# A change to a kernel

A Trainium2 kernel in raw Bass. Each change is traced through the code before it is run; then its result is given, and at the end why.

## The inputs

From the reference program:

~~~python
kernel_name = 'mk_decoder_postln_d2_seqx_r4_7a6aaf'
~~~

The reference program's inputs, by name, type and shape:

~~~text
x: float32 [8, 256, 256]
ctx_1024: float32 [8, 256, 256]
itok_BxSx64_0_2047: int32 [8, 256, 64]
mask_SxS_bc0: bool [256, 256]
L0_attn_w_qkv: float32 [768, 256]
L0_attn_w_o: float32 [256, 256]
L0_xattn_Wq: float32 [256, 256]
L0_xattn_Wk: float32 [256, 256]
L0_xattn_Wv: float32 [256, 256]
L0_xattn_hist_W: float32 [256, 512]
L0_xattn_hist_b: float32 [512]
L0_xattn_hist_ln_g: float32 [512]
L0_xattn_hist_ln_b: float32 [512]
L0_xattn_ctx_W1: float32 [512, 128]
L0_xattn_ctx_b1: float32 [128]
L0_xattn_ctx_W2: float32 [128, 1]
L0_xattn_ctx_b2: float32 [1]
L0_xattn_kg_W1: float32 [512, 256]
L0_xattn_kg_b1: float32 [256]
L0_xattn_kg_ln_g: float32 [256]
L0_xattn_kg_ln_b: float32 [256]
L0_xattn_kg_W2: float32 [256, 144]
L0_xattn_kg_b2: float32 [144]
L0_xattn_proj_W: float32 [256, 256]
L0_xattn_proj_b: float32 [256]
L0_ffn_norm1_w: float32 [256]
L0_ffn_norm2_w: float32 [256]
L0_ffn_Wq: float32 [256, 256]
L0_ffn_Wdkv: float32 [128, 256]
L0_ffn_Wuk: float32 [256, 128]
L0_ffn_Wuv: float32 [256, 128]
L0_ffn_Wo: float32 [256, 256]
L0_ffn_ln_g: float32 [128]
L0_ffn_ln_b: float32 [128]
L0_ffn_gate_w: float32 [4, 256]
L0_ffn_gate_b: float32 [4]
L0_ffn_W1: float32 [4, 1024, 256]
L0_ffn_b1: float32 [4, 1024]
L0_ffn_W2: float32 [4, 256, 1024]
L0_ffn_b2: float32 [4, 256]
L1_attn_qkv_w: float32 [768, 256]
L1_attn_qkv_b: float32 [768]
L1_attn_w1w: float32 [64, 256]
L1_attn_w2w: float32 [64, 256]
L1_attn_r1w: float32 [64, 256]
L1_attn_r2w: float32 [64, 256]
L1_attn_memv_w: float32 [256, 256]
L1_attn_memv_b: float32 [256]
L1_attn_memg_w: float32 [16, 256]
L1_attn_memg_b: float32 [16]
L1_attn_mem_scale: float32 [16]
L1_attn_iter_mix: float32 []
L1_attn_out_w: float32 [256, 256]
L1_attn_out_b: float32 [256]
L1_attn_decay_logits: float32 [16]
L1_xattn_W_q: float32 [256, 256]
L1_xattn_W_kv_down: float32 [128, 256]
L1_xattn_W_kv_up: float32 [512, 128]
L1_xattn_W_out: float32 [256, 256]
L1_ffn_W_Q: float32 [256, 256]
L1_ffn_W_K: float32 [256, 256]
L1_ffn_W_O: float32 [256, 256]
L1_ffn_W_inv: float32 [256, 256]
L1_ffn_V_fwd: float32 [8, 256, 64]
L1_ffn_W_fwd: float32 [8, 256, 64]
L1_ffn_U_fwd: float32 [8, 256, 64]
L1_ffn_b_fwd: float32 [8, 256]
L1_ffn_V_inv: float32 [8, 256, 64]
L1_ffn_W_inv_exp: float32 [8, 256, 64]
L1_ffn_U_inv: float32 [8, 256, 64]
L1_ffn_b_inv: float32 [8, 256]
L1_ffn_router_w1: float32 [256, 256]
L1_ffn_router_b1: float32 [256]
L1_ffn_router_w2: float32 [8, 256]
L1_ffn_router_b2: float32 [8]
L1_ffn_alpha_bi: float32 []
L1_ffn_expert_bias: float32 [8]
~~~

## The kernel

This version passes the check below. Parts that the changes do not touch are left out, as marked.

~~~python
from contextlib import ExitStack
from dataclasses import dataclass
import numpy as np
import concourse.bass as bass
from concourse import mybir
F32 = mybir.dt.float32
BF16 = mybir.dt.bfloat16
I32 = mybir.dt.int32
ALU = mybir.AluOpType
ACT = mybir.ActivationFunctionType
AX = mybir.AxisListType
P = 128
B, T, D = 8, 256, 256
TT = T // P
KT = D // P
H, HD = 16, 16
# ... lines 17 to 23 left out
NEG = -1.0e30
LN_EPS = 1e-5
# ... lines 26 to 45 left out
HIST_AT, HIST_N = offsets(HIST)
LAY0_AT, LAY0_N = offsets(LAY0)
LAY1_AT, LAY1_N = offsets(LAY1)
CONST_AT, CONST_N = offsets(CONST)
class Steps:
    def __init__(self, eng, own):
        self.eng, self.own, self.count, self.open = eng, own, {}, {}
    def post(self, ins, sem=None):
        sem = self.own if sem is None else sem
        n = self.count.get(sem.name, 0) + 1
        self.count[sem.name] = n
        ins.then_inc(sem, 1)
        self.open[sem.name] = (sem, n)
        return ins
    def settle(self):
        for sem, n in self.open.values():
            self.eng.wait_ge(sem, n)
        self.open = {}
class Ring:
    def __init__(self, banks, full, free):
        self.banks, self.full, self.free, self.filled, self.taken = banks, full, free, 0, 0
    def claim(self, pe):
        i, n = self.filled % len(self.banks), self.filled // len(self.banks)
        if n:
            pe.wait_ge(self.free[i], n)
        return self.banks[i]
    def fill(self, ins):
        ins.then_inc(self.full[self.filled % len(self.banks)], 1)
        self.filled += 1
    def moved(self, pe):
        for i in range(len(self.banks)):
            n = (self.filled - i + len(self.banks) - 1) // len(self.banks)
            if n:
                pe.wait_ge(self.free[i], n)
    def take(self, eng):
        i = self.taken % len(self.banks)
        eng.wait_ge(self.full[i], self.taken // len(self.banks) + 1)
        return self.banks[i]
    def release(self, steps, ins):
        steps.post(ins, self.free[self.taken % len(self.banks)])
        self.taken += 1
# ... lines 87 to 94 left out
def decoder(nc, x, ctxT, itok, hist, lay0, lay1, const, negm, feat, gate_d, kern_d, x4_d, q_d, k_d, out):
    with ExitStack() as ctx:
# ... lines 97 to 99 left out
        def S(name):
            if name not in names:
                names[name] = ctx.enter_context(nc.semaphore(name))
            return names[name]
        SC = ctx.enter_context(nc.psum_tensor("SC", [P, 512], F32))
        SM = [ctx.enter_context(nc.psum_tensor(f"SM{i}", [P, 512], F32)) for i in range(2)]
        PT = [ctx.enter_context(nc.psum_tensor(f"PT{i}", [P, 512], F32)) for i in range(2)]
        OA = ctx.enter_context(nc.psum_tensor("OA", [P, 512], F32))
        PJ = [ctx.enter_context(nc.psum_tensor(f"PJ{i}", [P, 512], F32)) for i in range(2)]
        oa_free = S("oa_free")
        qkv_full, qkv_free = [S(f"qkv_full{i}") for i in range(3)], [S(f"qkv_free{i}") for i in range(3)]
        pj_full, pj_free = [S(f"pj_full{i}") for i in range(3)], [S(f"pj_free{i}") for i in range(3)]
        arena = sb("arena", [P, max(LAY0_N, LAY1_N + 9700, HIST_N)])
        const_sb = sb("const_sb", [P, CONST_N])
        KB = sb("KB", [P, B * 144])
        kcols = sb("kcols", [P, KT, B * 9])
        HIST0 = arena.shape[1] - HIST_N
        def hist_w(name):
            a, n = HIST_AT[name]
            return arena[:, HIST0 + a:HIST0 + a + n]
# ... lines 120 to 125 left out
        def c(name):
            a, n = CONST_AT[name]
            return const_sb[:, a:a + n]
        def k3(ap, k):
            return ap.rearrange("p (k n) -> p k n", k=k)
        ident = c("ident")
        identb = sb("identb", [P, P], BF16)
        notmask = sb("notmask", [P, TT, T])
        masks = sb("masks", [P, 2, TT, T], BF16)
        ones = sb("ones", [P, T])
        OUT = sb("OUT", [P, TT, D])
        Xin = sb("Xin", [P, TT, D])
        X = sb("X", [P, TT, D])
        X2 = sb("X2", [P, TT, D])
        Y = sb("Y", [P, TT, D])
        Z = sb("Z", [P, TT, D])
        XT = sb("XT", [P, KT, T + 1])
        YT = sb("YT", [P, KT, T])
        CT = sb("CT", [P, KT, T])
        VS = sb("VS", [P, TT, H, 32])
        PRS = sb("PRS", [P, 8 * TT * T])
        QF = sb("QF", [P, KT, T + 2])
        KF = sb("KF", [P, KT, T + 2])
        mask_in = OUT[:].bitcast(I32)
        PR = [PRS[:, i * 512:(i + 1) * 512].rearrange("p (t n) -> p t n", t=TT) for i in range(4)]
        PS = [PRS[:, 2048 + i * 512:2560 + i * 512].rearrange("p (k n) -> p k n", k=2) for i in range(4)]
# ... lines 152 to 154 left out
        OT = sb("OT", [P, KT, T + 1])
# ... lines 156 to 158 left out
        AM = [sb(f"AM{i}", [P, TT, T + 2]) for i in range(2)]
# ... lines 160 to 165 left out
        small = sb("small", [P, 128])
        def norm(name):
            return Norm(sb("stats" + name, [P, TT, 6]), sb("mv" + name, [P, TT, 2]), sb("var" + name, [P, TT]),
                        sb("rstd" + name, [P, TT]), S("var_ready" + name), S("rstd_ready" + name))
        norm_a, norm_b = norm("_a"), norm("_b")
        stats, mv, var, rstd = norm_a.stats, norm_a.mv, norm_a.var, norm_a.rstd
        square = sb("square", [P, TT])
        rrms = sb("rrms", [P, TT])
        CC = sb("CC", [P, B, 4])
        big = sb("big", [P, H * (T + 2)])
# ... lines 176 to 179 left out
        QM = sb("QM", [P, 2, KT, T + 2])
        kcol = sb("kcol", [P, KT, 9])
        rT = sb("rT", [H, T])
        flag = sb("flag", [1, 1], I32)
# ... lines 184 to 186 left out
        parq = sb("parq", [P, 2])
        par1 = sb("par1", [P, 2])
# ... lines 189 to 202 left out
        def columns(pe, bank, w, actT, m0=0):
# ... lines 204 to 210 left out
        def two(bank, n=256):
            return bank[:, 0:2 * n].rearrange("p (a b) -> p a b", a=2)
# ... lines 213 to 221 left out
        def move(dve, st, ring, dst):
            bank = ring.take(dve)
            ring.release(st, dve.tensor_copy(dst, two(bank)))
        def tiles(src):
            return [src[:, t * D:(t + 1) * D] for t in range(TT)]
        def token_tiles(src):
            return [src[:, t, :] for t in range(TT)]
        def root_pool(pool, w, n):
            pool.wait_ge(w.var_ready, n)
            pool.tensor_tensor(w.rstd[:], w.var[:], c("half").broadcast_to([P, TT]), ALU.pow).then_inc(w.rstd_ready, 1)
        def moments(dve, st, w, src):
            for t in range(TT):
                st.post(dve.bn_stats(w.stats[:, t, :], src[t]))
            st.settle()
            for t in range(TT):
                st.post(dve.bn_aggr(w.mv[:, t, :], w.stats[:, t, :]))
            st.settle()
        def layernorm(dve, st, w, dst, src, n, flag=None):
            moments(dve, st, w, src)
            st.post(dve.tensor_scalar(w.var[:], w.mv[:, :, 1], 1.0, LN_EPS, ALU.mult, ALU.add), w.var_ready)
            dve.wait_ge(w.rstd_ready, n)
            for t in range(TT):
                st.post(dve.tensor_scalar(dst[t], src[t], w.mv[:, t, 0:1], w.rstd[:, t:t + 1],
                                          ALU.subtract, ALU.mult), flag)
# ... lines 246 to 297 left out
        ORDER = [8 * k + 2 * j + e for k in range(KT) for e in range(2) for j in range(4)]
# ... lines 299 to 310 left out
        def attention_pe(pe, mode, inst, KFd, between=None):
# ... lines 312 to 314 left out
            NB = len(banks)
# ... lines 316 to 334 left out
            def scores(i):
# ... lines 336 to 349 left out
                for s, h in pair:
# ... lines 351 to 357 left out
                    pe.matmul(bank[:, lo:hi], identb[:], flat(mask)[:, lo:hi], start=False, stop=True,
                              skip_group_check=True).then_inc(S("scores_ready"), 1)
# ... lines 360 to 392 left out
            def values(i):
# ... lines 394 to 396 left out
                for k in range(TT):
                    for d in range(2):
# ... lines 399 to 402 left out
                        src = PS[n % 4][:, 1, 0:P] if lo else PS[n % 4][:, k, :]
# ... lines 404 to 436 left out
        def attention_act(act, mode, inst):
            banks = score_banks(mode)
            NB = len(banks)
            base = inst * H
            lag = flip_lag(mode)
            def move_probs(s):
# ... lines 443 to 446 left out
                if causal_like(mode):
                    dst, src = PS[n % 4].rearrange("p k t -> p (k t)")[:, 0:3 * P], PT[n % 2][:, 0:3 * P]
                else:
                    dst, src = PS[n % 4], two(PT[n % 2])
                act.activation(dst, src, ACT.Copy).then_inc(S("probs_moved"), 1)
            def exponentials(s):
# ... lines 453 to 457 left out
                for t in range(TT):
                    r = region(mode, t)
                    cols = P if causal_like(mode) and t == 0 else T
                    dst, src = PR[n % 4][:, t, 0:cols], banks[s % NB][:, r * T:r * T + cols]
# ... lines 462 to 467 left out
            for i in range(attention_slots(mode)):
# ... lines 469 to 474 left out
                if i == attention_slots(mode) - 1:
                    act.wait_ge(S("values_done"), PAIRS * (inst + 1))
                    act.activation(YT[:], two(OA), ACT.Copy).then_inc(oa_free, 1)
# ... lines 478 to 483 left out
        def attention_dve(dve, st, mode, inst, counts=None, between=None):
            base = inst * H
            banks = score_banks(mode)
            NB = len(banks)
# ... lines 488 to 538 left out
        def clear_block():
            sems = list(names.values())
            with nc.Block() as block:
                @block.sync
                def _(sp):
                    for s in sems[0::5]:
                        sp.sem_clear(s)
                @block.scalar
                def _(act):
                    for s in sems[1::5]:
                        act.sem_clear(s)
                @block.vector
                def _(dve):
                    for s in sems[2::5]:
                        dve.sem_clear(s)
                @block.gpsimd
                def _(pool):
                    for s in sems[3::5]:
                        pool.sem_clear(s)
                @block.tensor
# ... lines 559 to 740 stand in the diff
                ring.fill(ins)
                ring.moved(pe)
                bank = ring.claim(pe)
# ... lines 744 to 750 stand in the diff
                                    KH.rearrange("h b n -> h (b n)"), start=True, stop=True)
                ring.fill(ins)
# ... lines 753 to 758 stand in the diff
                st.settle()
                st.post(dve.bn_stats(stats[0:B, 0, :], KP))
                st.settle()
# ... lines 762 to 773 stand in the diff
                ring.release(st, dve.tensor_tensor(K2, bank[0:B, 0:144], hist_w("kg_b2")[0:B, :], ALU.add))
                st.settle()
                st.post(dve.tensor_reduce(small[0:B, 16:32], K2v, AX.X, ALU.max))
# ... lines 777 to 782 stand in the diff
                st.post(dve.reciprocal(small[0:B, 48:64], small[0:B, 32:48]))
                st.settle()
# ... lines 785 to 819 stand in the diff
            return KB[:, 144 * b:144 * (b + 1)].rearrange("p (h a s) -> p h a s", h=H, a=3)
        HTv = [big[:, i * MT * T:(i + 1) * MT * T].rearrange("p (m t) -> p m t", m=MT) for i in range(2)]
# ... lines 822 to 830 left out
        def sequence_pe(pe, mode, i, ring, qkv):
# ... lines 832 to 859 left out
            W = k3(w0("xqkv"), 2)
# ... lines 861 to 886 left out
            add_rows(pe, SUM, YT, k3(w0("xproj"), 2)).then_inc(S("sum_ready"), 1)
# ... lines 888 to 924 left out
            add_rows(pe, SUM, YT, k3(w0("mo"), 2)).then_inc(S("sum_ready"), 1)
            yield
        def sequence_act(act, sa, mode, i, qkv, b):
# ... lines 928 to 953 left out
        def sequence_dve(dve, st, mode, i, ring, b):
# ... lines 955 to 1010 left out
            def prepare(slot):
# ... lines 1012 to 1017 stand in the diff
            yield from scale_dve(dve, st, ring, 2 * i)
# ... lines 1019 to 1061 left out
        def sequence_pool(pool, ps, mode, i, b):
# ... lines 1063 to 1094 left out
            def band_rows(s):
# ... lines 1096 to 1098 left out
                for a in range(3):
                    dst = band[s % 2] if a == 0 else btmp
# ... lines 1101 to 1115 left out
            pool.tensor_tensor(rrms[:], square[:], c("half").broadcast_to([P, TT]), ALU.pow).then_inc(S("rrms_ready"), 1)
            yield
            yield
            root_pool(pool, norm_a, 4 * i + 3)
            yield
# ... lines 1121 to 1129 stand in the diff
            bank = rd.claim(pe)
            for t in range(TT):
# ... lines 1132 to 1136 left out
            W = k3(w0("W1"), 2)
# ... lines 1138 to 1141 left out
            def down(e, j):
                if j == 0:
                    bank = rd.claim(pe)
                    pe.wait_ge(ru.free[0], 19 * i + 1 + 4 * (e + 1))
# ... lines 1146 to 1175 left out
            bank = rd.claim(pe)
            for k in range(KT):
# ... lines 1178 to 1186 stand in the diff
                bank = ru.take(act)
                for m in range(2):
                    col = e * MT + 2 * j + m
                    ins = act.activation(HTv[e % 2][:, 2 * j + m, :], bank[:, m * T:(m + 1) * T], ACT.Relu,
                                         bias=w0("b1")[:, col:col + 1])
# ... lines 1192 to 1264 left out
        def store_block(sp, i, b, ru_free, rd_free):
# ... lines 1266 to 1269 left out
                sp.dma_start(feat[b, m].rearrange("o q t -> (o q) t"),
                             FS[64 * (m % 2):64 * (m % 2) + 64, m // 2, :]).then_inc(S("feat_out"), 16)
# ... lines 1272 to 1277 stand in the diff
            ru = Ring([PJ[0]], [S("u_full")], [u_free])
            rd = Ring([PJ[1]], [S("d_full")], [d_free])
            n_seq = sequence_slots(mode)
            def stagger(sequence, mixture):
                alone(sequence(0), n_seq)
                for i in range(1, batches):
                    weave(sequence(i), n_seq, mixture(i - 1), MIXTURE_SLOTS)
                alone(mixture(batches - 1), MIXTURE_SLOTS)
# ... lines 1286 to 1291 stand in the diff
                        sp.dma_start(Xin[:], x_of(i + 1)).then_inc(S("x_in"), 16)
                    if i:
                        store_block(sp, i - 1, out_of(i - 1), u_free, d_free)
# ... lines 1295 to 1303 stand in the diff
                stagger(lambda i: sequence_dve(dve, sta, mode, i, ring, b_of(i)), lambda i: mixture_dve(dve, stb, i, rd))
            @block.gpsimd
            def _(pool):
                ps = Steps(pool, S("pool"))
                stagger(lambda i: sequence_pool(pool, ps, mode, i, b_of(i)), lambda i: mixture_pool(pool, i))
# ... lines 1309 to 1321 stand in the diff
                                    lambda i: x[bass.ds(b, 1)].rearrange("o p t d -> (o p) t d"),
# ... lines 1323 to 1325 left out
        with nc.Block() as block:
            @block.sync
            def _(sp):
                for i in range(B):
                    sp.dma_start(big[i * H:(i + 1) * H, 0:4096].rearrange("h (m n) -> h m n", m=4),
                                 feat[i + 1].rearrange("m (h c) t -> h m (c t)", h=H)).then_inc(S("feat_in"), 16)
                sp.dma_start(Z[:, 0, :], gate_d[1:B + 1].rearrange("b h t -> (b h) t")).then_inc(S("feat_in"), 16)
                sp.dma_start(arena[:, 0:LAY1_N], lay1).then_inc(S("lay1_in"), 16)
                sp.wait_ge(S("lay1_in"), 16)
            pl = big[:, 0:4096].rearrange("p (m c t) -> p m c t", m=4, c=4)
            free = arena[:, LAY1_N:LAY1_N + 7700]
# ... lines 1337 to 1351 left out
            def _(dve):
# ... lines 1353 to 1436 left out
                dve.wait_ge(pj_full[0], 1)
# ... lines 1438 to 1442 left out
            def _(act):
                act.wait_ge(S("feat_in"), 16 * (B + 1))
                act.activation(small[:, 8:9], c("decay"), ACT.Exp, scale=-1.0).then_inc(S("sig_exp"), 1)
                act.activation(small[:, 9:10], c("mix"), ACT.Exp, scale=-1.0).then_inc(S("sig_exp"), 1)
                act.activation(Z[:, 1, :], Z[:, 0, :], ACT.Identity, bias=c("memg_b")).then_inc(S("gate_biased"), 1)
                act.wait_ge(S("gate_biased"), 1)
                act.activation(Z[:, 0, :], Z[:, 1, :], ACT.Exp, scale=-1.0).then_inc(S("sig_exp"), 1)
# ... lines 1450 to 1452 left out
                act.activation(n2, n2, ACT.Exp, scale=-1.0).then_inc(S("score_exp"), 1)
            @block.tensor
            def _(pe):
# ... lines 1456 to 1487 left out
        def reader_pe(pe, i, ring, qkv):
# ... lines 1489 to 1493 left out
            W = k3(w1("qkv"), 2)
# ... lines 1495 to 1865 left out
            def stagger(reader, feed):
                alone(reader(0), READER_SLOTS)
                for i in range(1, B):
                    weave(reader(i), READER_SLOTS, feed(i - 1), FEED_SLOTS)
                alone(feed(B - 1), FEED_SLOTS)
# ... lines 1871 to 1893 left out
            def _(pe):
                stagger(lambda i: reader_pe(pe, i, ring, qkv), lambda i: feed_pe(pe, i, ru, rd, re))
            @block.vector
            def _(dve):
                sta, stb = Steps(dve, S("dve")), Steps(dve, S("dve_b"))
                sta.post(dve.tensor_copy(iotab, c("iota")))
                sta.settle()
                stagger(lambda i: reader_dve(dve, sta, i, ring), lambda i: feed_dve(dve, stb, i, rd, re, S("u_free")))
            @block.gpsimd
            def _(pool):
                stagger(lambda i: reader_pool(pool, i), lambda i: feed_pool(pool, i))
            @block.scalar
            def _(act):
                sa, sm = Steps(act, S("act")), Steps(act, S("act_b"))
                stagger(lambda i: reader_act(act, sa, i, qkv), lambda i: feed_act(act, sm, i, ru))
# ... lines 1909 to 1931 left out
    W = {"hist_W": chunks(a[p + "hist_W"]), "ctx_W1": chunks(a[p + "ctx_W1"]), "ctx_W2": a[p + "ctx_W2"],
         "ctx_b1": col(a[p + "ctx_b1"]), "kg_W1": chunks(a[p + "kg_W1"]), "kg_W2": chunks(a[p + "kg_W2"]),
         "hist_b": row(a[p + "hist_b"]), "hist_g": row(a[p + "hist_ln_g"]), "hist_lb": row(a[p + "hist_ln_b"]),
         "ctx_b2": row(a[p + "ctx_b2"]), "kg_b1": row(a[p + "kg_b1"]), "kg_g": row(a[p + "kg_ln_g"]),
         "kg_lb": row(a[p + "kg_ln_b"]), "kg_b2": row(a[p + "kg_b2"])}
# ... lines 1937 to 1988 left out
    head1 = np.zeros((128, 8), f32)
# ... lines 1990 to 2016 left out
    kern_d = nc.dram_tensor("kern_d", (B, 144), F32, kind="Internal").ap()
# ... lines 2018 to 2025 left out
~~~

## The check

Each version is built for the chip and then run in the instruction-level simulator with its race detector on. The run must end, and the outputs must be finite and agree with the reference within bounds. A version can fail by a data race, a semaphore race, a deadlock, NaN or inf, wrong values, a read of memory that it has not written, or a refusal by the build. The simulator fills memory that was never written with NaN and refuses most reads of bytes that still belong to an earlier tile.

## Change 1, to the kernel above

~~~diff
--- before.py
+++ after.py
@@ -559,182 +559,125 @@
                 def _(pe):
                     for s in sems[4::5]:
                         pe.sem_clear(s)
+        EARLY, LATE = LAY0_AT["W1"][0], LAY0_AT["w1w"][0]
+        HX = [PRS[:, n * 512:(n + 1) * 512].rearrange("p (k t) -> p k t", k=KT) for n in range(B)]
+        EH = [big[:, i * 512:(i + 1) * 512] for i in range(4)]
+        EHT = [big[:, 2048 + i * 1024:3072 + i * 1024].rearrange("p (k t) -> p k t", k=4) for i in range(2)]
+        EG = [arena[:, EARLY + n * 1024:EARLY + (n + 1) * 1024].rearrange("p (t f) -> p t f", t=TT) for n in range(B)]
+        A1 = [Y[:, i, :] for i in range(2)]
+        GROUPS = ((0, 5), (5, 8))
+        AWR = [Z[0:g1 - g0, i, :] for i, (g0, g1) in enumerate(GROUPS)]
+        AWS = [small[0:g1 - g0, 8 + 4 * i:12 + 4 * i] for i, (g0, g1) in enumerate(GROUPS)]
+        AWC = [small[:, 24 + 16 * i:24 + 16 * i + TT * (g1 - g0)].rearrange("p (t n) -> p t n", t=TT) for i, (g0, g1) in enumerate(GROUPS)]
+        W2P = small[:, 100:116]
+        KP = X2[0:B, 0, :]
+        KG = X2[0:B, 1, :]
+        KPT = YT[:, 0, 0:2 * B].rearrange("p (k b) -> p k b", k=2)
+        K2 = YT[0:B, 1, 0:144]
+        K2v = K2.rearrange("b (h n) -> b h n", n=9)
+        KH = YT[0:H, 0, 64:64 + 72].rearrange("h (b n) -> h b n", b=B)
+        PICK = Xin[0:B].rearrange("b t d -> b (t d)")
+        PICK2 = CT[0:B].rearrange("b t d -> b (t d)")
+        def pick(b):
+            src = PICK if b < 4 else PICK2
+            return src[:, b % 4 * P:(b % 4 + 1) * P]
         with nc.Block() as block:
+            hx = Ring([PJ[0], PJ[1], SM[0], SM[1]], [S(f"hx_full{i}") for i in range(4)], [S(f"hx_free{i}") for i in range(4)])
+            ht = Ring(PT, [S(f"ht_full{i}") for i in range(2)], [S(f"ht_free{i}") for i in range(2)])
+            a1 = Ring([OA], [S("a1_full")], [S("a1_free")])
+            ring = Ring(PJ, pj_full, pj_free)
             @block.sync
             def _(sp):
+                w = HIST_AT["ctx_W1"][0]
+                sp.dma_start(arena[:, HIST0:HIST0 + w], hist[:, 0:w]).then_inc(S("hist_w_in"), 16)
+                sp.dma_start(HX[0], ctxT[0]).then_inc(S("ctx_in0"), 16)
+                sp.dma_start(arena[:, HIST0 + w:HIST0 + HIST_N], hist[:, w:HIST_N]).then_inc(S("hist_in"), 16)
+                sp.dma_start(HX[1], ctxT[1]).then_inc(S("ctx_in1"), 16)
                 sp.dma_start(const_sb[:], const).then_inc(S("const_in"), 16)
-                sp.dma_start(mask_in, negm).then_inc(S("const_in"), 16)
-                sp.dma_start(arena[:, HIST0:HIST0 + HIST_N], hist).then_inc(S("hist_in"), 16)
+                for n in range(2, B):
+                    sp.dma_start(HX[n], ctxT[n]).then_inc(S(f"ctx_in{n}"), 16)
+                sp.dma_start(mask_in, negm).then_inc(S("mask_in"), 16)
+                sp.dma_start(arena[:, 0:EARLY], lay0[:, 0:EARLY]).then_inc(S("lay0_in"), 16)
+                sp.wait_ge(S("mask_in"), 16)
+                sp.wait_ge(S("lay0_in"), 16)
                 sp.wait_ge(S("flag_ready"), 1)
-            @block.vector
-            def _(dve):
-                st = Steps(dve, S("dve"))
-                st.post(dve.memset(ones[:], 1.0))
-                st.post(dve.memset(OT[:], 0.0))
-                st.post(dve.memset(QM[:], 0.0))
-                st.post(dve.memset(QF[:], 0.0))
-                st.post(dve.memset(KF[:], 0.0))
-                for i in range(2):
-                    st.post(dve.memset(AM[i][:], 0.0))
-                dve.wait_ge(S("const_in"), 32)
-                st.post(dve.tensor_copy(identb[:], ident))
-                for name, dst in (("headq", parq), ("head1", par1)):
-                    st.post(dve.tensor_reduce(dst[:], c(name).rearrange("p (j e) -> p e j", e=2), AX.X, ALU.add))
-                st.post(dve.tensor_scalar(masks[:, 0], mask_in, NEG, None, ALU.mult))
-                for t in range(TT):
-                    st.post(dve.tensor_scalar(masks[:, 1, TT - 1 - t, :], k3(c("causal"), TT)[:, t, :], NEG, None, ALU.mult))
-                st.post(dve.tensor_scalar(notmask[:], mask_in, -1.0, 1.0, ALU.mult, ALU.add))
-                dve.wait_ge(S("hist_in"), 16)
-                st.settle()
-                st.post(dve.tensor_copy(X[:], mask_in))
-                st.settle()
-                st.post(dve.tensor_tensor(X[:], X[:], k3(c("causal"), TT), ALU.not_equal))
-                st.settle()
-                st.post(dve.tensor_reduce(small[:, 0:1], X[:], AX.XY, ALU.add), S("differ_rows"))
-                dve.wait_ge(pj_full[0], 1)
-                st.post(dve.tensor_copy(flag[:], PJ[0][0:1, 0:1]), S("flag_ready"))
             @block.tensor
             def _(pe):
-                pe.wait_ge(S("differ_rows"), 1)
-                pe.matmul(PJ[0][0:1, 0:1], small[:, 0:1], ones[:, 0:1], start=True, stop=True).then_inc(pj_full[0], 1)
-        clear_block()
-        scratch = (big, PRS)
-        EH = [m[:, 0:1024].rearrange("p (t n) -> p t n", t=TT) for m in scratch]
-        EG = [m[:, 1024:2048].rearrange("p (t n) -> p t n", t=TT) for m in scratch]
-        EHT = [m[:, 2048:3072].rearrange("p (k t) -> p k t", k=4) for m in scratch]
-        A1 = [m[:, 3072:3328] for m in scratch]
-        awr = [m[0:1, 3328:3584] for m in scratch]
-        awc = [small[:, 2 * i:2 * i + 2] for i in range(2)]
-        awsum = [small[0:1, 8 + 4 * i:12 + 4 * i] for i in range(2)]
-        hist_x = [CT[:], Z[:]]
-        two_of = range(2)
-        PARTS = B // 2
-        PART = HIST0 // PARTS
-        with nc.Fori(0, B // 2) as pair:
-            with nc.Block() as block:
-                ring = Ring(PJ, pj_full, pj_free)
-                @block.sync
-                def _(sp):
-                    for i in two_of:
-                        sp.dma_start(hist_x[i], ctxT[0:B].rearrange("(n i) p k t -> n i p k t", i=2)[bass.ds(pair, 1), i].rearrange("o p k t -> (o p) k t")).then_inc(S(f"ctx_in{i}"), 16)
-                    sp.dma_start(arena[:, 0:PARTS * PART].rearrange("p (c n) -> p c n", c=PARTS)[:, bass.ds(pair, 1), :],
-                                 lay0[:, 0:PARTS * PART].rearrange("p (c n) -> p c n", c=PARTS)[:, bass.ds(pair, 1), :]
-                                 ).then_inc(S("lay0_in"), 16)
-                    for i in two_of:
-                        sp.wait_ge(S(f"ctx_in{i}"), 16)
-                    sp.wait_ge(S("lay0_in"), 16)
-                @block.tensor
-                def _(pe):
-                    W = k3(hist_w("hist_W"), KT)
-                    for i in two_of:
-                        pe.wait_ge(S(f"ctx_in{i}"), 16)
-                        for t in range(TT):
-                            bank = ring.claim(pe)
-                            for k in range(KT):
-                                ins = pe.matmul(bank[:], hist_x[i][:, k, t * P:(t + 1) * P], W[:, k, :], start=k == 0, stop=k == 1)
-                            ring.fill(ins)
-                    for i in two_of:
-                        pe.wait_ge(S("gelu_done"), TT * (i + 1))
-                        for c2 in range(2):
-                            bank = ring.claim(pe)
-                            for cc in range(2):
-                                for t in range(TT):
-                                    f = (2 * c2 + cc) * P
-                                    ins = pe.transpose(bank[:, cc * T + t * P:cc * T + (t + 1) * P], EG[i][:, t, f:f + P], ident)
-                            ring.fill(ins)
-                        ring.moved(pe)
-                        for k in range(4):
-                            ins = pe.matmul(SM[i][:, 0:T], k3(hist_w("ctx_W1"), 4)[:, k, :], EHT[i][:, k, :],
-                                            start=k == 0, stop=k == 3)
-                        ins.then_inc(S("a1_full"), 1)
-                    for i in two_of:
-                        pe.wait_ge(S("gelu_done"), 2 * TT + 1 + i)
-                        bank = ring.claim(pe)
-                        ring.fill(pe.matmul(bank[0:1, 0:T], hist_w("ctx_W2"), A1[i], start=True, stop=True))
-                    for i in two_of:
-                        pe.wait_ge(S("aw_ready"), i + 1)
-                        bank = ring.claim(pe)
-                        for t in range(TT):
-                            ins = pe.matmul(bank[:, t:t + 1], awr[i][:, t * P:(t + 1) * P], ones[0:1, 0:1], start=True, stop=True)
-                        ring.fill(ins)
-                    ring.moved(pe)
-                    for i in two_of:
-                        bank = ring.claim(pe)
+                W = k3(hist_w("hist_W"), KT)
+                def project(n, t):
+                    if t == 0:
+                        pe.wait_ge(S(f"ctx_in{n}"), 16)
+                    bank = hx.claim(pe)
+                    for k in range(KT):
+                        ins = pe.matmul(bank[:], HX[n][:, k, t * P:(t + 1) * P], W[:, k, :], start=k == 0, stop=k == 1)
+                    hx.fill(ins)
+                def turn(n):
+                    pe.wait_ge(S("gelu_done"), TT * (n + 1))
+                    for c2 in range(2):
+                        bank = ht.claim(pe)
+                        for cc in range(2):
+                            for t in range(TT):
+                                f = (2 * c2 + cc) * P
+                                ins = pe.transpose(bank[:, cc * T + t * P:cc * T + (t + 1) * P], EG[n][:, t, f:f + P], ident)
+                        ht.fill(ins)
+                def hidden(n):
+                    ht.moved(pe)
+                    bank = a1.claim(pe)
+                    for k in range(4):
+                        ins = pe.matmul(bank[:, 0:T], k3(hist_w("ctx_W1"), 4)[:, k, :], EHT[n % 2][:, k, :],
+                                        start=k == 0, stop=k == 3)
+                    a1.fill(ins)
+                def logit(n):
+                    i = 0 if n < GROUPS[0][1] else 1
+                    g0, g1 = GROUPS[i]
+                    pe.wait_ge(S("a1_free"), n + 1)
+                    if n == 0:
+                        pe.wait_ge(S("w2_ready"), 1)
+                    pe.matmul(SC[0:g1 - g0, i * T:(i + 1) * T], W2P[:, 8 - (n - g0):8 - (n - g0) + g1 - g0], A1[n % 2],
+                              start=n == g0, stop=n == g1 - 1, skip_group_check=True).then_inc(S("logit_done"), 1)
+                pe.wait_ge(S("hist_w_in"), 16)
+                for n in range(B + 3):
+                    if 0 <= n - 2 < B:
+                        if n == 2:
+                            pe.wait_ge(S("const_in"), 16)
+                            pe.wait_ge(S("hist_in"), 16)
+                        turn(n - 2)
+                    if n < B:
+                        project(n, 0)
+                    if 0 <= n - 2 < B:
+                        hidden(n - 2)
+                    if n < B:
+                        project(n, 1)
+                    if 0 <= n - 3 < B:
+                        logit(n - 3)
+                def weights(i):
+                    g0, g1 = GROUPS[i]
+                    pe.wait_ge(S("aw_ready"), i + 1)
+                    for t in range(TT):
+                        ins = pe.transpose(PT[i][:, t * (g1 - g0):(t + 1) * (g1 - g0)], AWR[i][:, t * P:(t + 1) * P],
+                                           ident[0:g1 - g0, 0:g1 - g0])
+                    ins.then_inc(S("aw_turned"), 1)
+                def context(i):
+                    g0, g1 = GROUPS[i]
+                    pe.wait_ge(S("awc_ready"), i + 1)
+                    for n in range(g0, g1):
                         for f in range(4):
                             for t in range(TT):
-                                ins = pe.matmul(bank[:, f:f + 1], EG[i][:, t, f * P:(f + 1) * P], awc[i][:, t:t + 1],
-                                                start=t == 0, stop=t == 1)
-                        ring.fill(ins)
-                @block.vector
-                def _(dve):
-                    st = Steps(dve, S("dve"))
-                    for i in two_of:
-                        for t in range(TT):
-                            bank = ring.take(dve)
-                            ring.release(st, dve.tensor_tensor(EH[i][:, t, :], bank[:], hist_w("hist_b"), ALU.add))
-                    for i in two_of:
-                        st.settle()
-                        layernorm(dve, st, norm_a, token_tiles(EH[i]), token_tiles(EH[i]), i + 1)
-                        st.settle()
-                        for t in range(TT):
-                            st.post(dve.tensor_tensor(EH[i][:, t, :], EH[i][:, t, :], hist_w("hist_g"), ALU.mult))
-                        st.settle()
-                        for t in range(TT):
-                            st.post(dve.tensor_tensor(EH[i][:, t, :], EH[i][:, t, :], hist_w("hist_lb"), ALU.add), S("eh_ready"))
-                    for i in two_of:
-                        for c2 in range(2):
-                            move(dve, st, ring, EHT[i][:, 2 * c2:2 * c2 + 2, :])
-                    for i in two_of:
-                        bank = ring.take(dve)
-                        ring.release(st, dve.tensor_scalar(awr[i], bank[0:1, 0:T], hist_w("ctx_b2")[0:1, :], None, ALU.add))
-                    st.settle()
-                    for i in two_of:
-                        st.post(dve.tensor_reduce(awsum[i][:, 0:1], awr[i], AX.X, ALU.max, negate=True), S("awmax"))
-                    for i in two_of:
-                        dve.wait_ge(S("awexp"), i + 1)
-                        st.post(dve.reciprocal(awsum[i][:, 2:3], awsum[i][:, 1:2]))
-                        st.settle()
-                        st.post(dve.tensor_scalar(awr[i], awr[i], awsum[i][:, 2:3], None, ALU.mult), S("aw_ready"))
-                    for i in two_of:
-                        bank = ring.take(dve)
-                        ring.release(st, dve.tensor_copy(awc[i], bank[:, 0:2]))
-                    for i in two_of:
-                        bank = ring.take(dve)
-                        ring.release(st, dve.tensor_copy(CC[:].rearrange("p (n i) f -> p n i f", i=2)[:, bass.ds(pair, 1), i, :].rearrange("p o f -> p (o f)"), bank[:, 0:4]))
-                    st.settle()
-                @block.gpsimd
-                def _(pool):
-                    for n in range(1, 3):
-                        root_pool(pool, norm_a, n)
-                @block.scalar
-                def _(act):
-                    for i in two_of:
-                        for t in range(TT):
-                            act.wait_ge(S("eh_ready"), TT * i + t + 1)
-                            act.activation(EG[i][:, t, :], EH[i][:, t, :], ACT.Gelu).then_inc(S("gelu_done"), 1)
-                    for i in two_of:
-                        act.wait_ge(S("a1_full"), i + 1)
-                        act.activation(A1[i], SM[i][:, 0:T], ACT.Gelu, bias=hist_w("ctx_b1")).then_inc(S("gelu_done"), 1)
-                    for i in two_of:
-                        act.wait_ge(S("awmax"), i + 1)
-                        act.activation(awr[i], awr[i], ACT.Exp, bias=awsum[i][:, 0:1],
-                                       accum_out=awsum[i][:, 1:2]).then_inc(S("awexp"), 1)
-            clear_block()
-        KP = big[0:B, 0:256]
-        KG = big[0:B, 256:512]
-        KPT = big[:, 512:528].rearrange("p (k b) -> p k b", k=2)
-        K2 = big[0:B, 528:672]
-        K2v = K2.rearrange("b (h n) -> b h n", n=9)
-        KH = big[0:H, 700:772].rearrange("h (b n) -> h b n", b=B)
-        with nc.Block() as block:
-            ring = Ring(PJ, pj_full, pj_free)
-            @block.tensor
-            def _(pe):
+                                ins = pe.matmul(SM[0][:, n * 4 + f:n * 4 + f + 1], EG[n][:, t, f * P:(f + 1) * P],
+                                                AWC[i][:, t, n - g0:n - g0 + 1], start=t == 0, stop=t == 1)
+                    return ins
+                ht.moved(pe)
+                hx.moved(pe)
+                weights(0)
+                context(0)
+                weights(1)
+                context(1).then_inc(S("cc_ready"), 1)
+                pe.wait_ge(S("cc_moved"), 1)
                 bank = ring.claim(pe)
                 for f in range(4):
                     ins = pe.matmul(bank[0:B, 0:256], CC[:, :, f], k3(hist_w("kg_W1"), 4)[:, f, :], start=f == 0, stop=f == 3)
                 ring.fill(ins)
-                pe.wait_ge(S("gelu_done"), 1)
+                pe.wait_ge(S("kg_gelu"), 1)
                 bank = ring.claim(pe)
                 for k in range(2):
                     ins = pe.transpose(bank[:, k * B:(k + 1) * B], KG[:, k * P:(k + 1) * P], ident[0:B, 0:B])
@@ -744,7 +687,18 @@
                 for k in range(2):
                     ins = pe.matmul(bank[0:B, 0:144], KPT[:, k, :], k3(hist_w("kg_W2"), 2)[:, k, :], start=k == 0, stop=k == 1)
                 ring.fill(ins)
-                pe.wait_ge(S("k_in"), 32)
+                pe.wait_ge(S("differ_rows"), 1)
+                pe.matmul(OA[0:1, 0:1], small[:, 0:1], ones[:, 0:1], start=True, stop=True).then_inc(S("differ_sum"), 1)
+                pe.wait_ge(S("k_ready"), 1)
+                bank = ring.claim(pe)
+                for n in range(9):
+                    ins = pe.transpose(bank[0:H, n * B:(n + 1) * B], K2v[:, :, n], ident[0:B, 0:B])
+                ring.fill(ins)
+                pe.wait_ge(S("picked"), 2)
+                for b in range(B):
+                    ins = pe.matmul([SM[0], SM[1], SC][b // 3][:, b % 3 * 144:(b % 3 + 1) * 144], pick(b), K2, start=True, stop=True)
+                ins.then_inc(S("kb_ready"), 1)
+                ring.moved(pe)
                 bank = ring.claim(pe)
                 for k in range(KT):
                     ins = pe.matmul(bank[:, k * 72:(k + 1) * 72], k3(c("heads_on"), KT)[0:H, k, :],
@@ -753,6 +707,71 @@
             @block.vector
             def _(dve):
                 st = Steps(dve, S("dve"))
+                st.post(dve.memset(W2P, 0.0))
+                st.settle()
+                def normalize(n):
+                    tiles_ = [EH[(TT * n + t) % 4] for t in range(TT)]
+                    if n >= 2:
+                        dve.wait_ge(S("gelu_done"), TT * (n - 1))
+                    for t in range(TT):
+                        bank = hx.take(dve)
+                        hx.release(st, dve.tensor_tensor(tiles_[t], bank[:], hist_w("hist_b"), ALU.add))
+                    st.settle()
+                    moments(dve, st, norm_a, tiles_)
+                    st.post(dve.tensor_scalar(var[:], mv[:, :, 1], LN_EPS, None, ALU.add), norm_a.var_ready)
+                    for t in range(TT):
+                        st.post(dve.scalar_tensor_tensor(tiles_[t], tiles_[t], mv[:, t, 0:1], hist_w("hist_g"),
+                                                         ALU.subtract, ALU.mult))
+                    st.settle()
+                    dve.wait_ge(norm_a.rstd_ready, n + 1)
+                    for t in range(TT):
+                        st.post(dve.scalar_tensor_tensor(tiles_[t], tiles_[t], rstd[:, t:t + 1], hist_w("hist_lb"),
+                                                         ALU.mult, ALU.add), S("eh_ready"))
+                dve.wait_ge(S("hist_in"), 16)
+                st.post(dve.tensor_copy(W2P[:, 8:9], hist_w("ctx_W2")), S("w2_ready"))
+                for n in range(B):
+                    normalize(n)
+                    if n == 1:
+                        dve.wait_ge(S("const_in"), 16)
+                        st.post(dve.tensor_copy(identb[:], ident))
+                        for name, dst in (("headq", parq), ("head1", par1)):
+                            st.post(dve.tensor_reduce(dst[:], c(name).rearrange("p (j e) -> p e j", e=2), AX.X, ALU.add))
+                        for t in range(TT):
+                            st.post(dve.tensor_scalar(masks[:, 1, TT - 1 - t, :], k3(c("causal"), TT)[:, t, :], NEG, None, ALU.mult))
+                def shifted(i):
+                    g0, g1 = GROUPS[i]
+                    dve.wait_ge(S("logit_done"), g1)
+                    st.post(dve.tensor_scalar(AWR[i], SC[0:g1 - g0, i * T:(i + 1) * T], hist_w("ctx_b2")[0:g1 - g0, :], None, ALU.add))
+                    st.settle()
+                    st.post(dve.tensor_reduce(AWS[i][:, 0:1], AWR[i], AX.X, ALU.max, negate=True), S("awmax"))
+                def divided(i):
+                    dve.wait_ge(S("awexp"), i + 1)
+                    st.post(dve.reciprocal(AWS[i][:, 2:3], AWS[i][:, 1:2]))
+                    st.settle()
+                    st.post(dve.tensor_scalar(AWR[i], AWR[i], AWS[i][:, 2:3], None, ALU.mult), S("aw_ready"))
+                def turned(i):
+                    g0, g1 = GROUPS[i]
+                    dve.wait_ge(S("aw_turned"), i + 1)
+                    st.post(dve.tensor_copy(AWC[i], PT[i][:, 0:TT * (g1 - g0)].rearrange("p (t n) -> p t n", t=TT)), S("awc_ready"))
+                shifted(0)
+                divided(0)
+                shifted(1)
+                turned(0)
+                divided(1)
+                turned(1)
+                dve.wait_ge(S("mask_in"), 16)
+                st.post(dve.tensor_scalar(masks[:, 0], mask_in, NEG, None, ALU.mult))
+                st.post(dve.tensor_scalar(notmask[:], mask_in, -1.0, 1.0, ALU.mult, ALU.add))
+                st.post(dve.tensor_copy(X[:], mask_in))
+                st.settle()
+                st.post(dve.tensor_tensor(X[:], X[:], k3(c("causal"), TT), ALU.not_equal))
+                st.settle()
+                st.post(dve.tensor_reduce(small[:, 0:1], X[:], AX.XY, ALU.add), S("differ_rows"))
+                for dst, b0 in ((PICK, 0), (PICK2, 4)):
+                    st.post(dve.tensor_copy(dst.rearrange("b (n p) -> b n p", n=4),
+                                            ident[0:B, b0:b0 + 4].unsqueeze(2).broadcast_to([B, 4, P])), S("picked"))
+                dve.wait_ge(S("cc_ready"), 1)
+                st.post(dve.tensor_copy(CC[:].rearrange("p b f -> p (b f)"), SM[0][:, 0:4 * B]), S("cc_moved"))
                 bank = ring.take(dve)
                 ring.release(st, dve.tensor_tensor(KP, bank[0:B, 0:256], hist_w("kg_b1")[0:B, :], ALU.add))
                 st.post(dve.memset(var[:], 1.0))
@@ -762,12 +781,10 @@
                 st.post(dve.bn_aggr(mv[0:B, 0, :], stats[0:B, 0, :]))
                 st.settle()
                 st.post(dve.tensor_scalar(var[0:B, 0:1], mv[0:B, 0, 1:2], LN_EPS, None, ALU.add), norm_a.var_ready)
-                dve.wait_ge(norm_a.rstd_ready, 1)
-                st.post(dve.tensor_scalar(KP, KP, mv[0:B, 0, 0:1], rstd[0:B, 0:1], ALU.subtract, ALU.mult))
-                st.settle()
-                st.post(dve.tensor_tensor(KP, KP, hist_w("kg_g")[0:B, :], ALU.mult))
-                st.settle()
-                st.post(dve.tensor_tensor(KP, KP, hist_w("kg_lb")[0:B, :], ALU.add), S("kp_ready"))
+                st.post(dve.scalar_tensor_tensor(KP, KP, mv[0:B, 0, 0:1], hist_w("kg_g")[0:B, :], ALU.subtract, ALU.mult))
+                st.settle()
+                dve.wait_ge(norm_a.rstd_ready, B + 1)
+                st.post(dve.scalar_tensor_tensor(KP, KP, rstd[0:B, 0:1], hist_w("kg_lb")[0:B, :], ALU.mult, ALU.add), S("kp_ready"))
                 bank = ring.take(dve)
                 ring.release(st, dve.tensor_copy(KPT, bank[:, 0:2 * B].rearrange("p (k b) -> p k b", k=2)))
                 bank = ring.take(dve)
@@ -777,6 +794,8 @@
                 st.settle()
                 st.post(dve.tensor_tensor(K2v, K2v, small[0:B, 16:32].unsqueeze(2).broadcast_to([B, H, 9]), ALU.subtract),
                         S("k_shift"))
+                dve.wait_ge(S("differ_sum"), 1)
+                st.post(dve.tensor_copy(flag[:], OA[0:1, 0:1]), S("flag_ready"))
                 dve.wait_ge(S("k_exp"), 1)
                 st.post(dve.tensor_reduce(small[0:B, 32:48], K2v, AX.X, ALU.add))
                 st.settle()
@@ -785,35 +804,59 @@
                 st.post(dve.tensor_tensor(K2v, K2v, small[0:B, 48:64].unsqueeze(2).broadcast_to([B, H, 9]), ALU.mult),
                         S("k_ready"))
                 bank = ring.take(dve)
+                ring.release(st, dve.tensor_copy(KH, bank[0:H, 0:72].rearrange("h (n b) -> h b n", b=B)))
+                bank = ring.take(dve)
                 ring.release(st, dve.tensor_copy(kcols[:], bank[:, 0:144].rearrange("p (k n) -> p k n", k=KT)))
                 st.settle()
             @block.gpsimd
             def _(pool):
-                root_pool(pool, norm_a, 1)
+                ps = Steps(pool, S("pool"))
+                ps.post(pool.memset(ones[:], 1.0))
+                for dst in (OT, QF, KF, AM[0], AM[1], QM, VS):
+                    ps.post(pool.memset(dst[:], 0.0))
+                pool.wait_ge(S("const_in"), 16)
+                for n in range(1, B + 2):
+                    root_pool(pool, norm_a, n)
+                ps.settle()
             @block.scalar
             def _(act):
+                def evict(n):
+                    if n >= 2:
+                        act.wait_ge(S("a1_full"), n - 1)
+                    for c2 in range(2):
+                        bank = ht.take(act)
+                        act.activation(EHT[n % 2][:, 2 * c2:2 * c2 + 2, :], two(bank), ACT.Copy).then_inc(ht.free[c2], 1)
+                        ht.taken += 1
+                def gelu_hidden(n):
+                    if n >= 2:
+                        act.wait_ge(S("logit_done"), n - 1)
+                    bank = a1.take(act)
+                    act.activation(A1[n % 2], bank[:, 0:T], ACT.Gelu, bias=hist_w("ctx_b1")).then_inc(S("a1_free"), 1)
+                    a1.taken += 1
+                for n in range(B + 2):
+                    if 0 <= n - 2 < B:
+                        evict(n - 2)
+                        gelu_hidden(n - 2)
+                    if n < B:
+                        for t in range(TT):
+                            act.wait_ge(S("eh_ready"), TT * n + t + 1)
+                            act.activation(EG[n][:, t, :], EH[(TT * n + t) % 4], ACT.Gelu).then_inc(S("gelu_done"), 1)
+                for i in range(2):
+                    act.wait_ge(S("awmax"), i + 1)
+                    act.activation(AWR[i], AWR[i], ACT.Exp, bias=AWS[i][:, 0:1], accum_out=AWS[i][:, 1:2]).then_inc(S("awexp"), 1)
                 act.wait_ge(S("kp_ready"), 1)
-                act.activation(KG, KP, ACT.Gelu).then_inc(S("gelu_done"), 1)
+                act.activation(KG, KP, ACT.Gelu).then_inc(S("kg_gelu"), 1)
                 act.wait_ge(S("k_shift"), 1)
                 act.activation(K2, K2, ACT.Exp).then_inc(S("k_exp"), 1)
-            @block.sync
-            def _(sp):
-                sp.wait_ge(S("k_ready"), 1)
-                sp.dma_start(kern_d, K2).then_inc(S("k_out"), 16)
-                sp.wait_ge(S("k_out"), 16)
-                sp.dma_start(KB[:], kern_d.rearrange("b n -> (b n)").unsqueeze(0).broadcast_to([P, B * 144])).then_inc(S("k_in"), 16)
-                sp.dma_start(KH, kern_d.rearrange("b (h n) -> h b n", n=9)).then_inc(S("k_in"), 16)
-                sp.wait_ge(S("k_in"), 32)
+                act.wait_ge(S("kb_ready"), 1)
+                for j, bank in enumerate((SM[0], SM[1], SC)):
+                    n = min(3, B - 3 * j) * 144
+                    act.activation(KB[:, j * 432:j * 432 + n], bank[:, 0:n], ACT.Copy).then_inc(S("kb_moved"), 1)
+                act.wait_ge(S("kb_moved"), 3)
         clear_block()
-        with nc.Block() as block:
-            @block.sync
-            def _(sp):
-                sp.dma_start(arena[:, PARTS * PART:LAY0_N], lay0[:, PARTS * PART:LAY0_N]).then_inc(S("lay0_in"), 16)
-                sp.wait_ge(S("lay0_in"), 16)
-            @block.vector
-            def _(dve):
-                dve.memset(VS[:], 0.0)
-        clear_block()
+        def load_rest(sp):
+            sp.dma_start(arena[:, LATE:LAY0_N], lay0[:, LATE:LAY0_N]).then_inc(S("tail_in"), 16)
+            sp.dma_start(arena[:, EARLY:LATE], lay0[:, EARLY:LATE]).then_inc(S("experts_in"), 16)
         def head_taps(b):
             return kcols[:, :, 9 * b:9 * b + 9]
         def token_taps(b):
@@ -1012,6 +1055,8 @@
                 if mode == "near" and slot < 3:
                     combine_high(slot)
                 if slot == 4:
+                    if mode == "near" and i == 0:
+                        dve.wait_ge(S("tail_in"), 16)
                     st.post(dve.tensor_tensor(Y[:], X[:], w0("proj_b").unsqueeze(1).broadcast_to([P, TT, D]), ALU.add),
                             S("biased"))
             yield from attention_dve(dve, st, mode, 2 * i, between=prepare)
@@ -1121,9 +1166,12 @@
             yield from idle(4 + attention_slots("causal") + 2)
             root_pool(pool, norm_a, 4 * (i + 1))
             yield
-        def mixture_pe(pe, i, ru, rd):
+        def mixture_pe(pe, i, ru, rd, loads):
             ZTc = ZT[:]
             pe.wait_ge(S("zn_ready"), 2 * (i + 1))
+            if loads and i == 0:
+                pe.wait_ge(S("tail_in"), 16)
+                pe.wait_ge(S("experts_in"), 16)
             flip(pe, ru, Zb[i % 2])
             yield
             ru.moved(pe)
@@ -1178,9 +1226,11 @@
                 ins = pe.matmul(bank[0:H, 0:T], k3(w0("memg"), 2)[:, k, :], OT[:, k, 1:T + 1], start=k == 0, stop=k == 1)
             rd.fill(ins)
             yield
-        def mixture_act(act, sb_, i, ru):
+        def mixture_act(act, sb_, i, ru, loads):
             bank = ru.take(act)
             ru.release(sb_, act.activation(ZT[:], two(bank), ACT.Copy))
+            if loads and i == 0:
+                act.wait_ge(S("tail_in"), 16)
             yield
             yield
             def relu(e, j):
@@ -1272,6 +1322,7 @@
             sp.wait_ge(rd_free, 6 * (i + 1))
             sp.dma_start(gate_d[b].rearrange("o h t -> (o h) t"), GS[:]).then_inc(S("feat_out"), 16)
         def layer0_programs(block, mode, batches, x_of, out_of, b_of):
+            loads = mode == "near"
             ring = Ring(score_banks("near"), pj_full, pj_free)
             qkv = Ring(score_banks("near"), qkv_full, qkv_free)
             u_free, d_free = S("u_free"), S("d_free")
@@ -1286,6 +1337,8 @@
             @block.sync
             def _(sp):
                 sp.dma_start(Xin[:], x_of(0)).then_inc(S("x_in"), 16)
+                if loads:
+                    load_rest(sp)
                 for i in range(batches):
                     if i + 1 < batches:
                         sp.wait_ge(S("x_used"), i + 1)
@@ -1295,9 +1348,12 @@
                 store_block(sp, batches - 1, out_of(batches - 1), u_free, d_free)
                 sp.wait_ge(S("x_in"), 16 * batches)
                 sp.wait_ge(S("feat_out"), 96 * batches)
+                if loads:
+                    sp.wait_ge(S("tail_in"), 16)
+                    sp.wait_ge(S("experts_in"), 16)
             @block.tensor
             def _(pe):
-                stagger(lambda i: sequence_pe(pe, mode, i, ring, qkv), lambda i: mixture_pe(pe, i, ru, rd))
+                stagger(lambda i: sequence_pe(pe, mode, i, ring, qkv), lambda i: mixture_pe(pe, i, ru, rd, loads))
             @block.vector
             def _(dve):
                 sta, stb = Steps(dve, S("dve")), Steps(dve, S("dve_b"))
@@ -1309,13 +1365,20 @@
             @block.scalar
             def _(act):
                 sa, sm = Steps(act, S("act")), Steps(act, S("act_b"))
-                stagger(lambda i: sequence_act(act, sa, mode, i, qkv, b_of(i)), lambda i: mixture_act(act, sm, i, ru))
+                stagger(lambda i: sequence_act(act, sa, mode, i, qkv, b_of(i)), lambda i: mixture_act(act, sm, i, ru, loads))
         differs = nc.values_load(flag[:])
         with nc.If(differs == 0):
             with nc.Block() as block:
                 layer0_programs(block, "near", B, lambda i: x[i], lambda i: slice(i + 1, i + 2), lambda i: i)
             clear_block()
         with nc.Else():
+            with nc.Block() as block:
+                @block.sync
+                def _(sp):
+                    load_rest(sp)
+                    sp.wait_ge(S("tail_in"), 16)
+                    sp.wait_ge(S("experts_in"), 16)
+            clear_block()
             with nc.Fori(0, B) as b:
                 with nc.Block() as block:
                     layer0_programs(block, "conv", 1,
~~~

### Trace

1. The hunks in order.
 - First block: HX in PRS, EH/EHT in `big`, EG in `arena` from EARLY, A1 in Y, AWR in Z, AWS/AWC/W2P in `small`, and KP to KH in X2/YT. PICK uses Xin and CT. Rings: hx (PJ0, PJ1, SM0, SM1), ht (PT), a1 (OA), ring (PJ). The pair loop and the DRAM round trip through `kern_d` go.
 - PE gets project, turn, hidden, logit, weights and context, then the kernel generator with `picked` and `kb_ready`.
 - DVE gets normalize, shifted, divided, turned. Pool takes the memsets. ACT takes evict, gelu_hidden, KB.
 - `load_rest` with `tail_in` and `experts_in`. Waits are added in sequence_dve, mixture_pe, mixture_act and SP, plus a block in Else.

2. Capacities. PRS is 8·2·256 = 4096 columns, and eight HX of 512 fill it. `big` has 16·258 = 4128; EH takes 0:2048 and EHT 2048:4096. In `small`, AWS is 8:16, AWC 24:34 and 40:46, W2P 100:116. The later maxima, sums and reciprocals at 16:64 overwrite AWC, but DVE has passed `dve.wait_ge(S("cc_ready"), 1)`, posted by the last context matmul. EG takes 8192 columns from EARLY; the offset tables are left out, so overlap with HIST0 cannot be checked.

3. First reads of hist data. DVE waits `hist_in` only, while the first part is on `hist_w_in`. Could `hist_b` arrive late? It is read after DVE's own `dve.wait_ge(S("hist_in"), 16)` and after `hx.take`, whose matmul follows `pe.wait_ge(S("hist_w_in"), 16)`, so both parts have landed before the read. ctx_W1 starts the second part, covered on PE by `hist_in` at n=2. The position of ctx_W2 is in left-out lines.

4. hx and EH. Image n is fills 2n and 2n+1; fill 4 (n=2) claims PJ0 after free value 1, released by DVE for image 0. normalize(2) rewrites EH[0], EH[1] after `gelu_done` ≥ 2, image 0's two Gelus. normalize(7) waits for 12, images 0 to 5. `var` is rewritten only after `rstd_ready` n+1. Pool rewrites rstd after var_ready n+2, which follows a settle covering `eh_ready`. The result (x−mean)·g·rstd+b equals the old order.

5. The PE/ACT cycle. At n=2 PE does turn(0), project(2,0), hidden(0), project(2,1). ACT at n=2 evicts image 0 after its Gelus of images 0 and 1. hidden(0) waits `ht.moved`, met by evict(0). gelu_hidden(2), at ACT n=4, needs logit_done 1; logit(0) is at PE n=3, after hidden(1), which needs evict(1) and, through `a1.claim`, gelu_hidden(0), which ACT issues before evict(1). project(4,0) needs fill 4's release, from normalize(2), which needs gelu 0 only. At the end, n=10, PE runs only logit(7), needing a1_free 8 from ACT n=9. No cycle closes. EHT[n%2] is rewritten after a1_full n−1, so hidden(n−2) is complete; A1[n%2] after logit(n−2).

6. Logits. Column 8 of W2P holds ctx_W2 and the rest is zero, so the slice starting at 8−(n−g0) puts it in column n−g0. For n=4 the slice is 4:9, w2 in column 4; for n=7 it is 6:9, column 2. The first matmul of each group has start, so rows accumulate zeros elsewhere. Group 1 starts at n=5 and clears bits across SC's bank and quadrant. The Trainium skill, on PSUM, states that this clears bits and not data, and group 0 has stopped by then.

7. Can DVE read SC while PE writes it? `shifted(0)` waits `logit_done` ≥ 5 and reads SC[0:5, 0:256]; logits 5 to 7 write SC[0:3, 256:512], same bank and quadrant. The PSUM page warns that any address in the bank and quadrant collides. No semaphore makes logit(5) wait for this read. The time distance is: logit(5) stands at the end of PE n=8, after hidden(6), whose `ht.moved` needs evict(6). ACT issues evict(6) after Gelu(7, t=1), which waits eh_ready 16, DVE's last instruction before shifted(0). So DVE's 256-column read starts as a 512-column Gelu starts, and two 512-column copies and four matmuls follow that Gelu before logit(5). The bytes are disjoint and the accesses fall apart in time, yet the order is by timing only. This stays a risk if the detector orders whole banks.

8. Softmax tail. DVE order is shifted(0), divided(0), shifted(1), turned(0), divided(1), turned(1). ACT exponentiates after gelu_hidden(7), which needs nothing from those. PE weights(0) needs aw_ready 1, context(0) awc_ready 1, weights(1) aw_ready 2; no wait points back. weights use PT after `ht.moved`, context uses SM0 after `hx.moved`. Each column's two matmuls are consecutive, so clearing bits harms no finished sum.

9. Kernel generator. PE fills of `ring`: KP, KPT, K2, KH, kcols; DVE takes five. Transposes give [h, n·8+b], and the copy uses "h (n b) -> h b n", matching KH. PICK[k, n, :] = ident[k, b0+n], so the matmul gives row b of K2 on all 128 partitions. KB copies are 432, 432 and 288 columns, 1152 = 8·144. SM0 is reused after `cc_moved`, SC after shifted(1), OA after a1_free 8. flag waits for differ_sum, which PE issues before waiting for k_ready.

10. Moved memsets. `ones` is now Pool's, with no settle before root_pool; PE reads it after differ_rows. DVE has passed rstd_ready 8 by then, raised by a later Pool instruction. The Trainium skill says each Q7 core starts N+1 only after its share of N and completion needs all eight cores, so rstd_ready covers the earlier memsets. OT, QF, KF, AM, QM and VS are settled before the block ends.

11. Late loads. `load_rest` overwrites EG and hist space after clear_block. PE waits both semaphores before the first experts, DVE waits `tail_in` before proj_b, and ACT before its biases. SP waits both before the block ends, so the later clear is ordered. Else waits both in its own block. Which weights lie before EARLY is left out. Removed k_in and k_out waits guarded DMAs that are gone.

12. Weighing: counts, masks and reuse close. The riskiest access is shifted(0)'s read of SC beside logit(5), separated by the evict(6) dependency through `ht.moved` rather than by a direct wait; the hidden arena offsets come next. A pass is forecast, with a data race on the SC bank as the chief alternative.

Verdict before the run: it passes the check (chance of passing: 68 in 100).

### Result

The version failed with a data race.

~~~text
PsumBankConflict: PSUM bank conflict (core 0): PE WRITE(SC) and the earlier DVE READ(SC) both use PSUM bank 0, partitions 0-31, and nothing orders them: the earlier instruction is DVE instruction #96 and engine PE is only synchronized with DVE instructions through #95.
Prior Instruction I-589 : DVE TensorScalarPtr wait:S[logit_done]>=5 out=[dt.float32@Z_set:[[512, 5], [1, 256]]] in=[dt.float32@SC_set:[[512, 5], [1, 256]], dt.float32@arena_set+24251:[[25164, 5], [1, 1]]] op0=AluOpType.add reverse0=False op1=AluOpType.bypass reverse1=False apply_transpose=False is_tensor_scalar_addr=False is_scalar_tensor_tensor=False is_tensor_tensor_scan=False negate_second_output=False  update:S[dve]++1
Current Instruction I-260 :  PE Matmult wait:S[a1_free]>=6 out=[dt.float32@SC_set+256:[[512, 3], [1, 256]]] in=[dt.float32@Y_set+256:[[512, 128], [1, 256]], dt.float32@small_set+108:[[128, 128], [1, 3]]] start_tensor_calc=True stop_tensor_calc=False tile_size=(128, 32) tile_position=(0, 0)  update:S[logit_done]++1
~~~

## Trying a fix

Step 7 found this fault: DVE #96 (I-589) is the read of `SC` in `shifted(0)`, and PE I-260, with `a1_free` >= 6, is `logit(5)`. PE reaches only DVE #95. `logit(5)` needs a wait on that read; `awmax` 1 follows it through `st.settle()`.

~~~diff
--- before.py
+++ after.py
@@ -634,4 +634,6 @@
                     if n == 0:
                         pe.wait_ge(S("w2_ready"), 1)
+                    if n == GROUPS[1][0]:
+                        pe.wait_ge(S("awmax"), 1)
                     pe.matmul(SC[0:g1 - g0, i * T:(i + 1) * T], W2P[:, 8 - (n - g0):8 - (n - g0) + g1 - g0], A1[n % 2],
                               start=n == g0, stop=n == g1 - 1, skip_group_check=True).then_inc(S("logit_done"), 1)
~~~

`awmax` 1 comes from an instruction that DVE issues after settling the `SC` read, so logits 5 to 7 are ordered behind it. No cycle closes: `shifted(0)` needs `logit(4)` and `normalize(7)`, whose projections PE issued at n=7. The second `awmax` increment needs `logit_done` 8, hence follows the wait. Other printed bank handovers have waits. A fault in arena offsets or late loads, which rest on left-out lines, could still appear. Chance of passing: 77 in 100.

The patched version passed the check.

The run confirms that waiting for `awmax` 1 orders `logit(5)` behind the read of `SC`, with no deadlock; the patched version was not run on a chip. The patch cures the fault. It gives up the overlap of logits 5 to 7 with `shifted(0)`, and holds PE through the max reduction as well. A semaphore posted on the `tensor_scalar` itself would release PE after the read, and a bank that nothing else uses would need no such wait for group 1, but this block already uses all eight.

## Why change 1 failed

The rule that decides is the Trainium skill's, on PSUM: guard by bank and 32-partition quadrant, not by address. Columns 0 to 255 and 256 to 511 of `SC` are disjoint bytes under one guard. Before the change each image's logits went through `ring`, where `ring.claim(pe)` waits for the release that DVE posts on its read.

On a chip the page says an overlap raises `PSUM_COLLISION` and gives wrong data. The intervening ACT and PE work makes overlap improbable, but no semaphore excludes it; not run.

The trace in hindsight. Step 7 found the exact pair, cited the rule that any address in the bank and quadrant collides, and noted that "No semaphore makes logit(5) wait for this read." It then let durations stand in for an order: "the accesses fall apart in time", "a risk if the detector orders whole banks". The chain it followed, from `eh_ready` 16 through the Gelu and `evict(6)` to `ht.moved`, starts at the DVE instruction before the read, so it leaves the read itself unordered. The check runs with a race detector on, so that was the answer. Step 12 then called this chain a separation and forecast a pass. The patched version adds the one wait that step 7 had found missing.

Step 10 holds: that an instruction's completion needs all eight cores does not by itself show that an earlier Pool memset's writes are complete, but the step also states that each core finishes its share of N before it starts N+1. That order covers `ones`, since the completion of the power instruction needs all eight cores and each of them has by then finished its share of the memset.

To carry over. When a change packs two results into column ranges of one PSUM bank and quadrant, check that every read or write of one by another engine is ordered by semaphores against the matmuls of the other, before them or after them; a dependency chain that leaves the other engine just before its access does not order that access.
